# A change to a kernel

A Trainium2 kernel in Tile for eight cores. Each change is traced through the code before it is run; then its result is given, and at the end why.

## The inputs

From the reference program:

~~~python
kernel_name = 'mk_conv_seq_d1_conv_nchw384_r4_a9dfc2'
~~~

The reference program's inputs, by name, type and shape, before any split over the cores:

~~~text
x: bfloat16 [32, 96, 56, 56]
L0_conv_g1: bfloat16 [96]
L0_conv_b1: bfloat16 [96]
L0_conv_w_qkv: bfloat16 [96, 288]
L0_conv_b_qkv: bfloat16 [288]
L0_conv_w_proj: bfloat16 [96, 96]
L0_conv_b_proj: bfloat16 [96]
L0_conv_g2: bfloat16 [96]
L0_conv_b2: bfloat16 [96]
L0_conv_w_fc1: bfloat16 [96, 192]
L0_conv_b_fc1: bfloat16 [192]
L0_conv_w_fc2: bfloat16 [192, 96]
L0_conv_b_fc2: bfloat16 [96]
~~~

## The kernel

This version passes the check below.

~~~python
import numpy as np
import concourse.bass as bass
import concourse.tile as tile
from concourse import mybir
from concourse.libnrt import (
    PhysicalAddress,
    get_dma_mask_from_physical,
    logical_to_physical_core_id,
)
BF = mybir.dt.bfloat16
F32 = mybir.dt.float32
I32 = mybir.dt.int32
ACT = mybir.ActivationFunctionType
ALU = mybir.AluOpType
N_IMG = 4
C = 96
T = 3136
TP = 3584
BT = 392
PRE = "L0_conv_"
def input_shard_spec():
    return {"x": (("core_a", "core_b", "hbm"), None, None, None)}
def _constants():
    eye = np.eye(128, dtype=np.float32)
    center = np.eye(96, dtype=np.float32) - 1.0 / 96.0
    onehot = np.zeros((96, 7), np.float32)
    onehot[:, 3] = 1.0
    hmask = np.zeros((96, 4), np.float32)
    for p in range(96):
        hmask[p, (p // 8) % 4] = 1.0
    mj = np.zeros((96, 3, 64), np.float32)
    mi = np.zeros((96, 3, 4, 49), np.float32)
    reg = np.zeros((3, 49), np.int64)
    for r in range(7):
        for c in range(7):
            reg[0, r * 7 + c] = int(c >= 4)
            reg[1, r * 7 + c] = int(r >= 4)
            reg[2, r * 7 + c] = 2 * int(r >= 4) + int(c >= 4)
    for g in range(3):
        for t in range(3):
            for k in range(4):
                ind = (reg[t] == k).astype(np.float32)
                if not ind.any():
                    continue
                mj[32 * g + k, t, :49] = -100.0 * (1.0 - ind)
                mi[32 * g + k, t, :, :] = ind[None, :]
    return eye, center, onehot, hmask, mj.reshape(96, -1), mi.reshape(96, -1)
def kernel(tc, ins, outs):
    nc = tc.nc
    x_in = ins["x"]
    out = outs[0]
    P = lambda k: ins[PRE + k]
    stage = nc.dram_tensor("stage_in", [7, N_IMG, 2, C, T // 2], BF)
    from contextlib import ExitStack
    with ExitStack() as es:
        es.enter_context(nc.allow_low_precision(reason="bf16 activations"))
        const = es.enter_context(tc.tile_pool(name="const", bufs=1))
        sb = es.enter_context(tc.tile_pool(name="sb", bufs=2))
        dr = es.enter_context(tc.tile_pool(name="dr", bufs=2, space=bass.MemoryType.DRAM))
        psS = es.enter_context(tc.tile_pool(name="psS", bufs=2, space=bass.MemoryType.PSUM))
        psM = es.enter_context(tc.tile_pool(name="psM", bufs=4, space=bass.MemoryType.PSUM))
        def mm_psum(parts=128, cols=512, dt=F32):
            return psM.tile([parts, cols], dt, name="mm", tag="mm")
        xn = []
        for n in range(N_IMG):
            t = sb.tile([C, 56, 56], BF, name="xn")
            nc.sync.dma_start(out=t[:, 0:53, :], in_=x_in[n, :, 3:56, :])
            nc.sync.dma_start(out=t[:, 53:56, :], in_=x_in[n, :, 0:3, :])
            xn.append(t)
        eye, center, onehot, hmask, mj, mi = _constants()
        def const_load(name, arr, dt):
            src = nc.inline_tensor(arr, name=name + "_src")
            t = const.tile(list(arr.shape), dt, name=name)
            nc.gpsimd.dma_start(t[:], src[:])
            return t
        identb = const_load("identb", eye, BF)
        centf = const_load("centf", center, F32)
        oneh = const_load("oneh", onehot, BF)
        hm = const_load("hm", hmask, F32)
        mjt = const_load("mjt", mj, BF)
        mit = const_load("mit", mi, BF)
        def col_load(key, lo, hi):
            t16 = const.tile([hi - lo, 1], BF, name=f"{key}{lo}_h")
            nc.scalar.dma_start(out=t16[:], in_=P(key)[lo:hi].rearrange("(c o) -> c o", o=1))
            t = const.tile([hi - lo, 1], F32, name=f"{key}{lo}_f")
            nc.vector.tensor_copy(out=t[:], in_=t16[:])
            return t16, t
        wqkv_b = const.tile([C, 288], BF, name="wqkv_b")
        nc.scalar.dma_start(out=wqkv_b[:], in_=P("w_qkv")[:, :])
        wp = const.tile([C, C], BF, name="wp")
        nc.scalar.dma_start(out=wp[:], in_=P("w_proj")[:, :])
        w1_b = const.tile([C, 192], BF, name="w1_b")
        nc.scalar.dma_start(out=w1_b[:], in_=P("w_fc1")[:, :])
        w2a = const.tile([128, C], BF, name="w2a")
        nc.scalar.dma_start(out=w2a[:], in_=P("w_fc2")[0:128, :])
        w2b = const.tile([128, 2, C], BF, name="w2b")
        nc.vector.memset(w2b[:], 0.0)
        nc.scalar.dma_start(out=w2b[0:64, 0, :], in_=P("w_fc2")[128:192, :])
        nc.scalar.dma_start(out=w2b[64:128, 1, :], in_=P("w_fc2")[128:192, :])
        g1h, g1 = col_load("g1", 0, 96)
        b1h, b1 = col_load("b1", 0, 96)
        g2h, g2 = col_load("g2", 0, 96)
        b2h, b2 = col_load("b2", 0, 96)
        _, bq = col_load("b_qkv", 0, 96)
        _, bk = col_load("b_qkv", 96, 192)
        _, bv = col_load("b_qkv", 192, 288)
        _, bp = col_load("b_proj", 0, 96)
        _, bf1a = col_load("b_fc1", 0, 128)
        bf1b16 = const.tile([128, 1], BF, name="bf1b16")
        for h in range(2):
            nc.scalar.dma_start(out=bf1b16[64 * h:64 * h + 64, :],
                                in_=P("b_fc1")[128:192].rearrange("(c o) -> c o", o=1))
        _, bf2 = col_load("b_fc2", 0, 96)
        epsc = const.tile([128, 1], F32, name="epsc")
        nc.vector.memset(epsc[:], 1e-5)
        wgf = const.tile([C, 288], F32, name="wgf")
        nc.vector.tensor_scalar(out=wgf[:], in0=wqkv_b[:], scalar1=g1[:], scalar2=None, op0=ALU.mult)
        ps = mm_psum()
        nc.tensor.matmul(ps[0:96, 0:288], lhsT=centf[:], rhs=wgf[:], start=True, stop=True)
        wq = const.tile([C, 96], BF, name="wq")
        nc.vector.tensor_scalar(out=wq[:], in0=ps[0:96, 0:96], scalar1=8 ** -0.5, scalar2=None, op0=ALU.mult)
        wkv = const.tile([C, 192], BF, name="wkv")
        nc.vector.tensor_copy(out=wkv[:], in_=ps[0:96, 96:288])
        w1f = const.tile([C, 192], F32, name="w1f")
        nc.vector.tensor_scalar(out=w1f[:], in0=w1_b[:], scalar1=g2[:], scalar2=None, op0=ALU.mult)
        ps = mm_psum()
        nc.tensor.matmul(ps[0:96, 0:192], lhsT=centf[:], rhs=w1f[:], start=True, stop=True)
        w1 = const.tile([C, 192], BF, name="w1")
        nc.vector.tensor_copy(out=w1[:], in_=ps[0:96, 0:192])
        ps = mm_psum()
        for i in range(3):
            nc.tensor.matmul(ps[0:96, 2 * i:2 * i + 1], lhsT=wqkv_b[:, 96 * i:96 * i + 96], rhs=b1h[:],
                             start=True, stop=True)
        nc.tensor.matmul(ps[0:128, 8:9], lhsT=w1_b[:, 0:128], rhs=b2h[:], start=True, stop=True)
        nc.tensor.matmul(ps[0:64, 10:11], lhsT=w1_b[:, 128:192], rhs=b2h[:], start=True, stop=True)
        nc.tensor.matmul(ps[64:128, 10:11], lhsT=w1_b[:, 128:192], rhs=b2h[:], start=True, stop=True)
        qb = const.tile([C, 1], F32, name="qb")
        nc.vector.tensor_scalar(out=qb[:], in0=ps[0:96, 0:1], scalar1=bq[:], scalar2=8 ** -0.5,
                                op0=ALU.add, op1=ALU.mult)
        kb = const.tile([C, 1], F32, name="kb")
        nc.vector.tensor_scalar(out=kb[:], in0=ps[0:96, 2:3], scalar1=bk[:], scalar2=None, op0=ALU.add)
        vb = const.tile([C, 1], F32, name="vb")
        nc.vector.tensor_scalar(out=vb[:], in0=ps[0:96, 4:5], scalar1=bv[:], scalar2=None, op0=ALU.add)
        fb1a = const.tile([128, 1], F32, name="fb1a")
        nc.vector.tensor_scalar(out=fb1a[:], in0=ps[:, 8:9], scalar1=bf1a[:], scalar2=None, op0=ALU.add)
        fb1b = const.tile([128, 1], F32, name="fb1b")
        nc.vector.tensor_tensor(out=fb1b[:], in0=ps[:, 10:11], in1=bf1b16[:], op=ALU.add)
        wpf = const.tile([C, C], F32, name="wpf")
        nc.vector.tensor_copy(out=wpf[:], in_=wp[:])
        ps = mm_psum()
        nc.tensor.matmul(ps[0:96, 0:1], lhsT=wpf[:], rhs=vb[:], start=True, stop=True)
        pb = const.tile([C, 1], F32, name="pb")
        nc.vector.tensor_scalar(out=pb[:], in0=ps[0:96, 0:1], scalar1=bp[:], scalar2=None, op0=ALU.add)
        NB = 3
        kpads, vbds, pts = [], [], []
        for i in range(NB):
            t = const.tile([C, 8, 64], BF, name=f"kpad{i}")
            nc.gpsimd.memset(t[:], 0.0)
            kpads.append(t)
            t = const.tile([128, 4, 2, 12, 9], BF, name=f"vbd{i}")
            nc.gpsimd.memset(t[:], 0.0)
            nc.gpsimd.memset(t[0:49, :, 0, :, 8:9], 1.0)
            nc.gpsimd.memset(t[64:113, :, 1, :, 8:9], 1.0)
            vbds.append(t)
        NPT = 6
        for i in range(NPT):
            t = const.tile([128, 4 * 196 + 16], BF, name=f"pt{i}")
            nc.gpsimd.memset(t[:, 784:800], 1.0)
            pts.append(t)
        def padded(name, num, cols):
            ts = []
            for i in range(num):
                t = const.tile([C, cols], BF, name=f"{name}{i}")
                nc.gpsimd.memset(t[:, T:cols], 0.0)
                ts.append(t)
            return ts
        xss = padded("xs", 2, T + 16)
        xwp = padded("xw", 3, TP)
        fp = padded("f", 2, TP)
        xs2s = [const.tile([C, T], BF, name=f"xs2_{i}") for i in range(2)]
        qbds = []
        for i in range(2):
            t = const.tile([C, 4, T], BF, name=f"qbd{i}")
            (nc.vector if i == 0 else nc.gpsimd).memset(t[:], 0.0)
            qbds.append(t)
        ones = const.tile([C, 1], BF, name="ones")
        nc.vector.memset(ones[:], 1.0)
        def layernorm(src, dst):
            x2 = sb.tile([C, TP], BF, name="x2")
            nc.vector.tensor_tensor(out=x2[:], in0=src[:], in1=src[:], op=ALU.mult)
            st = mm_psum()
            for part, s in enumerate((src, x2)):
                v = s[:].rearrange("p (a c) -> p c a", c=28)
                for c in range(28):
                    k = part * 28 + c
                    nc.tensor.matmul(st[:, k:k + 1], lhsT=v[:, c, :], rhs=ones[:], start=True, stop=True)
            ms = sb.tile([128, 56], F32, name="ms")
            nc.vector.tensor_scalar(out=ms[:], in0=st[:, 0:56], scalar1=1.0 / 96, scalar2=None, op0=ALU.mult)
            var = sb.tile([128, 28], F32, name="var")
            sq = sb.tile([128, 28], F32, name="sq")
            y = sb.tile([128, 28], F32, name="y")
            nc.vector.tensor_tensor(out=sq[:], in0=ms[:, 0:28], in1=ms[:, 0:28], op=ALU.mult)
            nc.vector.tensor_tensor(out=var[:], in0=ms[:, 28:56], in1=sq[:], op=ALU.subtract)
            nc.vector.tensor_scalar(out=var[:], in0=var[:], scalar1=0.0, scalar2=1e-5, op0=ALU.max, op1=ALU.add)
            nc.vector.tensor_scalar(out=y[:].bitcast(I32), in0=var[:].bitcast(I32), scalar1=1, scalar2=None,
                                    op0=ALU.logical_shift_right)
            nc.vector.tensor_scalar(out=y[:].bitcast(I32), in0=y[:].bitcast(I32), scalar1=-1.0,
                                    scalar2=float(0x5F3759DF), op0=ALU.mult, op1=ALU.add)
            r = sb.tile([128, 28], BF, name="rr")
            for it in range(3):
                nc.vector.tensor_tensor(out=sq[:], in0=y[:], in1=y[:], op=ALU.mult)
                nc.vector.scalar_tensor_tensor(out=sq[:], in0=sq[:], scalar=-0.5, in1=var[:], op0=ALU.mult,
                                               op1=ALU.mult)
                nc.vector.scalar_tensor_tensor(out=(r if it == 2 else y)[:], in0=sq[:], scalar=1.5, in1=y[:],
                                               op0=ALU.add, op1=ALU.mult)
            rd = dr.tile([112, 28], BF, name="rd")
            nc.sync.dma_start(out=rd[:], in_=r[0:112, :])
            rb = sb.tile([C, T], BF, name="rb")
            nc.sync.dma_start(out=rb[:], in_=rd[:].rearrange("a b -> (a b)").partition_broadcast(C))
            yield
            for h in range(2):
                hs = slice(h * 1568, h * 1568 + 1568)
                nc.vector.tensor_tensor(out=dst[:, hs], in0=src[:, hs], in1=rb[:, hs], op=ALU.mult)
                yield
        def permute(n):
            xw = xwp[n % 3]
            d = xw[:, 0:T].rearrange("p (wr wc r c) -> p wr wc r c", wr=8, wc=8, r=7)
            s = xn[n][:].rearrange("p (wr r) c -> p wr r c", r=7)
            for wr in range(8):
                o_ = d[:, wr, 0:7].rearrange("p w r c -> p r w c")
                i_ = s[:, wr, :, 3:52].rearrange("p r (w c) -> p r w c", c=7)
                if n == 0 and wr % 2:
                    nc.vector.tensor_copy(out=o_, in_=i_)
                else:
                    nc.gpsimd.tensor_copy(out=o_, in_=i_)
                if wr % 2:
                    yield
            nc.gpsimd.tensor_copy(out=d[:, :, 7, :, 0:4], in_=s[:, :, :, 52:56])
            nc.gpsimd.tensor_copy(out=d[:, :, 7, :, 4:7], in_=s[:, :, :, 0:3])
            yield
        cnt = {"b": 0, "pt": 0}
        def qproj(n, xs):
            qt = sb.tile([C, T], BF, name="qt")
            for b in range(8):
                ps = mm_psum()
                nc.tensor.matmul(ps[0:96, 0:BT], lhsT=wq[:], rhs=xs[:, b * BT:b * BT + BT], start=True, stop=True)
                nc.vector.tensor_scalar(out=qt[:, b * BT:(b + 1) * BT], in0=ps[0:96, 0:BT], scalar1=qb[:],
                                        scalar2=None, op0=ALU.add)
                if b % 4 == 3:
                    hs = slice((b - 3) * BT, (b + 1) * BT)
                    for r in range(4):
                        for g in range(3):
                            rows = slice(32 * g + 8 * r, 32 * g + 8 * r + 8)
                            nc.sync.dma_start(out=qbds[n % 2][rows, r, hs], in_=qt[rows, hs])
                    yield
        def band(n, wr):
            xw, xs, f, qbd = xwp[n % 3], xss[n % 2], fp[n % 2], qbds[n % 2]
            t0 = wr * BT
            kp = kpads[cnt["b"] % NB]
            vbd = vbds[cnt["b"] % NB]
            cnt["b"] += 1
            ps = mm_psum()
            nc.tensor.matmul(ps[0:96, 0:BT], lhsT=wkv[:, 0:96], rhs=xs[:, t0:t0 + BT], start=True, stop=True)
            nc.vector.tensor_copy(out=kp[:, :, 0:49], in_=ps[0:96, 0:BT].rearrange("p (w j) -> p w j", j=49))
            ps = mm_psum()
            wins = [[(dp * 4 + y), (dp * 4 + 2 + y)] for dp in range(2) for y in range(2)]
            for pr in range(4):
                for w in range(2):
                    win = wins[pr][w]
                    nc.tensor.matmul(ps[64 * w:64 * w + 64, 96 * pr:96 * pr + 96],
                                     lhsT=xs[:, t0 + win * 49:t0 + win * 49 + 64], rhs=wkv[:, 96:192],
                                     start=True, stop=True)
            for w in range(2):
                s = slice(64 * w, 64 * w + 49)
                (nc.vector.tensor_copy if w else nc.scalar.copy)(out=vbd[s, :, w, :, 0:8],
                                      in_=ps[s, 0:384].rearrange("p (a h d) -> p a h d", a=4, h=12))
            ptg = []
            for g in range(3):
                S = psS.tile([128, 2, 512], F32, name="S")
                gs = slice(32 * g, 32 * g + 32)
                for pr in range(4):
                    for w in range(2):
                        win = wins[pr][w]
                        o = S[64 * w:64 * w + 64, pr // 2, (pr % 2) * 196:(pr % 2) * 196 + 196]
                        mt = (1 if wr == 7 else -1) if win < 7 else (2 if wr == 7 else 0)
                        nc.tensor.matmul(o, lhsT=kp[gs, win, :],
                                         rhs=qbd[gs, :, t0 + win * 49:t0 + win * 49 + 49],
                                         start=True, stop=(mt < 0))
                        if mt >= 0:
                            nc.tensor.matmul(o, lhsT=mjt[gs, mt * 64:mt * 64 + 64],
                                             rhs=mit[gs, mt * 196:mt * 196 + 196], start=False, stop=True)
                pt = pts[cnt["pt"] % NPT]
                cnt["pt"] += 1
                nc.scalar.activation(out=pt[:, 0:784].rearrange("p (a c) -> p a c", a=2), in_=S[:, :, 0:392],
                                     func=ACT.Exp)
                ptg.append(pt)
            ps = mm_psum()
            ov = ps[:, 0:432].rearrange("p (a w h e) -> p a w h e", a=2, w=2, h=12)
            for dp in range(2):
                for h in range(12):
                    for y in range(2):
                        pr = dp * 2 + y
                        c0 = pr * 196 + (h % 4) * 49
                        nc.tensor.matmul(ov[64 * y:64 * y + 64, dp, :, h, :],
                                         lhsT=ptg[h // 4][:, c0:c0 + 64], rhs=vbd[:, pr, :, h, :],
                                         start=True, stop=True)
            rs = sb.tile([128, 48], F32, name="rs", bufs=3)
            o2 = ps[:, 0:432].rearrange("p (b e) -> p b e", e=9)
            nc.vector.reciprocal(out=rs[:].rearrange("p (b o) -> p b o", o=1), in_=o2[:, :, 8:9])
            on = sb.tile([128, 4, 96], BF, name="on", bufs=3)
            nc.vector.tensor_tensor(out=on[:].rearrange("p a (h d) -> p (a h) d", d=8), in0=o2[:, :, 0:8],
                                    in1=rs[:].rearrange("p (b o) -> p b o", o=1).to_broadcast([128, 48, 8]),
                                    op=ALU.mult)
            pt_ = mm_psum(128, 512, BF)
            for a in range(4):
                nc.tensor.transpose(pt_[0:96, 128 * a:128 * a + 128], on[:, a, :], identb[:])
            ot = sb.tile([C, BT], BF, name="ot", bufs=3)
            nc.scalar.copy(out=ot[:].rearrange("p (w i) -> p w i", i=49),
                                  in_=pt_[0:96, :].rearrange("p (w i) -> p w i", i=64)[:, :, 0:49])
            ps = mm_psum()
            nc.tensor.matmul(ps[0:96, 0:BT], lhsT=wp[:], rhs=ot[:], start=True, stop=True)
            nc.vector.scalar_tensor_tensor(out=f[:, t0:t0 + BT], in0=ps[0:96, 0:BT], scalar=pb[:],
                                           in1=xw[:, t0:t0 + BT], op0=ALU.add, op1=ALU.add)
        def ln2(n):
            yield from layernorm(fp[n % 2], xs2s[n % 2])
        def mlp(n):
            f, xs2 = fp[n % 2], xs2s[n % 2]
            for half in range(2):
                ow = sb.tile([C, 28, 56], BF, name="ow")
                for bp2 in range(2):
                    t0 = half * 1568 + bp2 * 784
                    hb = mm_psum()
                    h1s = []
                    for k in range(2):
                        ha = mm_psum()
                        nc.tensor.matmul(ha[:, 0:BT], lhsT=w1[:, 0:128], rhs=xs2[:, t0 + k * BT:t0 + k * BT + BT],
                                         start=True, stop=True)
                        nc.tensor.matmul(hb[64 * k:64 * k + 64, 0:BT], lhsT=w1[:, 128:192],
                                         rhs=xs2[:, t0 + k * BT:t0 + k * BT + BT], start=True, stop=True)
                        h1 = sb.tile([128, BT], BF, name="h1", bufs=4)
                        nc.scalar.activation(out=h1[:], in_=ha[:, 0:BT], func=ACT.Gelu, bias=fb1a[:])
                        h1s.append(h1)
                    h2 = sb.tile([128, BT], BF, name="h2", bufs=2)
                    nc.scalar.activation(out=h2[:], in_=hb[:, 0:BT], func=ACT.Gelu, bias=fb1b[:])
                    for k in range(2):
                        tt = t0 + k * BT
                        ps = mm_psum()
                        nc.tensor.matmul(ps[0:96, 0:BT], lhsT=w2a[:], rhs=h1s[k][:], start=True, stop=False)
                        nc.tensor.matmul(ps[0:96, 0:BT], lhsT=w2b[:, k, :], rhs=h2[:], start=False, stop=True)
                        o = sb.tile([C, BT], BF, name="o", bufs=3)
                        nc.vector.scalar_tensor_tensor(out=o[:], in0=ps[0:96, 0:BT], scalar=bf2[:],
                                                       in1=f[:, tt:tt + BT], op0=ALU.add, op1=ALU.add)
                        lr = (bp2 * 2 + k) * 7
                        d = ow[:, lr:lr + 7, :]
                        s = o[:].rearrange("p (w r c) -> p r w c", w=8, r=7)
                        nc.gpsimd.tensor_copy(out=d[:, :, 3:52].rearrange("p r (w c) -> p r w c", c=7),
                                              in_=s[:, :, 0:7, :])
                        nc.gpsimd.tensor_copy(out=d[:, :, 52:56], in_=s[:, :, 7, 0:4])
                        nc.gpsimd.tensor_copy(out=d[:, :, 0:3], in_=s[:, :, 7, 4:7])
                yield n, half, ow
        groups = [list(range(8))]
        tcc = es.enter_context(tc.collective(replica_groups=groups, shared_outs=[stage[:]], sems=2 * N_IMG))
        def rows_out(imgs, half):
            if half == 0:
                return [((0, 28), (3, 31))]
            return [((0, 25), (31, 56)), ((25, 28), (0, 3))]
        def emit_out(n, half, ow):
            ch = n * 2 + half
            if ow is not None:
                for (a0, a1), (i0, i1) in rows_out(n, half):
                    nc.sync.dma_start(out=out[n, :, i0:i1, :], in_=ow[:, a0:a1, :])
            for arm in tc.SwitchCoreId([mybir.EngineType.Pool, mybir.EngineType.SP], n=256):
                rank = arm.logical % 8
                base = arm.logical - rank
                phys = [logical_to_physical_core_id(base + r, arm.node_id_4) for r in range(8)]
                pa = PhysicalAddress.from_phys(phys[0], node_id=arm.node_id_4)
                if rank:
                    if ow is not None:
                        tcc.remote_dma(stage[rank - 1, n, half], ow[:].rearrange("p a b -> p (a b)"),
                                       remote_sem=tcc.sems[ch], pid=pa.pnc, routing_id=pa.rid,
                                       dma_engine_mask=get_dma_mask_from_physical(phys[rank], phys[0]))
                elif ch > 0:
                    if ch == 1:
                        tcc.wait_entry_barrier(synchronizes=[stage[:]])
                    pn, ph = divmod(ch - 1, 2)
                    inc = sum(bin(get_dma_mask_from_physical(phys[r], phys[0])).count("1") for r in range(1, 8))
                    tcc.wait_inc(tcc.sems[ch - 1], inc, acquire=[stage[:, pn, ph]])
                    for (a0, a1), (i0, i1) in rows_out(pn, ph):
                        dst = out[:, :, i0:i1, :].rearrange("(r m) c a b -> m c r (a b)", m=4)[pn, :, 1:8, :]
                        src = stage[:, pn, ph, :, a0 * 56:a1 * 56].rearrange("r c t -> c r t")
                        nc.sync.dma_start(out=dst, in_=src)
        def prep(n):
            yield from permute(n)
            yield from layernorm(xwp[n % 3], xss[n % 2])
            yield from qproj(n, xss[n % 2])
        def drain(g):
            for _ in g:
                pass
        def step(g, k=1):
            for _ in range(k):
                next(g, None)
        with tc.manual_schedule(engines={mybir.EngineType.Activation}):
            drain(prep(0))
            for n in range(N_IMG + 1):
                nxt = prep(n + 1) if n + 1 < N_IMG else iter(())
                l2 = ln2(n - 1) if n else iter(())
                for b in range(8):
                    if n < N_IMG:
                        band(n, b)
                    if b == 0:
                        step(l2)
                    if b == 2:
                        drain(l2)
                    if b == 3 and n:
                        for item in mlp(n - 1):
                            emit_out(*item)
                    step(nxt, 2)
                drain(nxt)
            emit_out(N_IMG, 0, None)
~~~

## The check

Each version is built for the chip and then run in the instruction-level simulator with its race detector on. The run must end, and the outputs must be finite and agree with the reference within bounds. A version can fail by a data race, a semaphore race, a deadlock, NaN or inf, wrong values, a read of memory that it has not written, or a refusal by the build. The simulator fills memory that was never written with NaN and refuses most reads of bytes that still belong to an earlier tile. Tile gives a tile its slot at its first write; tiles of one tag take their slots in the order in which the code first writes them, while other ready work may be reordered; a deadlock over slots is found when the kernel is built. The race detector takes semaphore waits and drains, with what follows from them, as order. Queue order serves between TensorE's matmuls and transposes, except in the row-tile case below; on another engine it does not order a compute instruction's write after an earlier compute instruction's read, whatever the distance. It also counts as data races, when nothing orders them, two engines on one PSUM bank and 32-partition quadrant, reads included; two matmuls from different row tiles of one tiling mode into one bank and quadrant; and two Pool instructions in which different Q7 cores both read or both write the same 16 partitions, the cores being counted from each operand's start partition. A wait on an engine's compute instruction covers its earlier compute instructions. Most reads of SBUF or PSUM bytes last written under another tensor's name are refused, padding included.

## Change 1, to the kernel above

~~~diff
--- before.py
+++ after.py
@@ -185,42 +185,54 @@
             qbds.append(t)
         ones = const.tile([C, 1], BF, name="ones")
         nc.vector.memset(ones[:], 1.0)
-        def layernorm(src, dst):
-            x2 = sb.tile([C, TP], BF, name="x2")
-            nc.vector.tensor_tensor(out=x2[:], in0=src[:], in1=src[:], op=ALU.mult)
+        def layernorm(src, dst, halves):
+            h0, nc_ = halves[0], 14 * len(halves)
+            c0 = h0 * 1568
+            ntok = 112 * nc_
+            w = 128 * nc_
+            x2 = sb.tile([C, TP], BF, name="x2", bufs=1)
+            for k in range(len(halves)):
+                q = slice(c0 + k * (w // len(halves)), c0 + (k + 1) * (w // len(halves)))
+                o = slice(q.start - c0, q.stop - c0)
+                nc.vector.tensor_tensor(out=x2[:, o], in0=src[:, q], in1=src[:, q], op=ALU.mult)
+                yield
             st = mm_psum()
-            for part, s in enumerate((src, x2)):
-                v = s[:].rearrange("p (a c) -> p c a", c=28)
-                for c in range(28):
-                    k = part * 28 + c
+            for part, sv in enumerate((src[:, c0:c0 + w], x2[:, 0:w])):
+                v = sv.rearrange("p (a c) -> p c a", c=nc_)
+                for c in range(nc_):
+                    k = part * nc_ + c
                     nc.tensor.matmul(st[:, k:k + 1], lhsT=v[:, c, :], rhs=ones[:], start=True, stop=True)
+                    if c % 14 == 13:
+                        yield
             ms = sb.tile([128, 56], F32, name="ms")
-            nc.vector.tensor_scalar(out=ms[:], in0=st[:, 0:56], scalar1=1.0 / 96, scalar2=None, op0=ALU.mult)
-            var = sb.tile([128, 28], F32, name="var")
-            sq = sb.tile([128, 28], F32, name="sq")
-            y = sb.tile([128, 28], F32, name="y")
-            nc.vector.tensor_tensor(out=sq[:], in0=ms[:, 0:28], in1=ms[:, 0:28], op=ALU.mult)
-            nc.vector.tensor_tensor(out=var[:], in0=ms[:, 28:56], in1=sq[:], op=ALU.subtract)
-            nc.vector.tensor_scalar(out=var[:], in0=var[:], scalar1=0.0, scalar2=1e-5, op0=ALU.max, op1=ALU.add)
-            nc.vector.tensor_scalar(out=y[:].bitcast(I32), in0=var[:].bitcast(I32), scalar1=1, scalar2=None,
+            nc.vector.tensor_scalar(out=ms[:, 0:2 * nc_], in0=st[:, 0:2 * nc_], scalar1=1.0 / 96, scalar2=None,
+                                    op0=ALU.mult)
+            var = sb.tile([128, 28], F32, name="var")[:, 0:nc_]
+            sq = sb.tile([128, 28], F32, name="sq")[:, 0:nc_]
+            y = sb.tile([128, 28], F32, name="y")[:, 0:nc_]
+            r = sb.tile([128, 28], BF, name="rr")[:, 0:nc_]
+            nc.vector.tensor_tensor(out=sq, in0=ms[:, 0:nc_], in1=ms[:, 0:nc_], op=ALU.mult)
+            nc.vector.tensor_tensor(out=var, in0=ms[:, nc_:2 * nc_], in1=sq, op=ALU.subtract)
+            nc.vector.tensor_scalar(out=var, in0=var, scalar1=0.0, scalar2=1e-5, op0=ALU.max, op1=ALU.add)
+            nc.vector.tensor_scalar(out=y.bitcast(I32), in0=var.bitcast(I32), scalar1=1, scalar2=None,
                                     op0=ALU.logical_shift_right)
-            nc.vector.tensor_scalar(out=y[:].bitcast(I32), in0=y[:].bitcast(I32), scalar1=-1.0,
+            nc.vector.tensor_scalar(out=y.bitcast(I32), in0=y.bitcast(I32), scalar1=-1.0,
                                     scalar2=float(0x5F3759DF), op0=ALU.mult, op1=ALU.add)
-            r = sb.tile([128, 28], BF, name="rr")
             for it in range(3):
-                nc.vector.tensor_tensor(out=sq[:], in0=y[:], in1=y[:], op=ALU.mult)
-                nc.vector.scalar_tensor_tensor(out=sq[:], in0=sq[:], scalar=-0.5, in1=var[:], op0=ALU.mult,
-                                               op1=ALU.mult)
-                nc.vector.scalar_tensor_tensor(out=(r if it == 2 else y)[:], in0=sq[:], scalar=1.5, in1=y[:],
+                nc.vector.tensor_tensor(out=sq, in0=y, in1=y, op=ALU.mult)
+                nc.vector.scalar_tensor_tensor(out=sq, in0=sq, scalar=-0.5, in1=var, op0=ALU.mult, op1=ALU.mult)
+                nc.vector.scalar_tensor_tensor(out=r if it == 2 else y, in0=sq, scalar=1.5, in1=y,
                                                op0=ALU.add, op1=ALU.mult)
-            rd = dr.tile([112, 28], BF, name="rd")
-            nc.sync.dma_start(out=rd[:], in_=r[0:112, :])
+            rd = dr.tile([112, 28], BF, name="rd")[:, 0:nc_]
+            nc.sync.dma_start(out=rd, in_=r[0:112])
             rb = sb.tile([C, T], BF, name="rb")
-            nc.sync.dma_start(out=rb[:], in_=rd[:].rearrange("a b -> (a b)").partition_broadcast(C))
-            yield
-            for h in range(2):
-                hs = slice(h * 1568, h * 1568 + 1568)
-                nc.vector.tensor_tensor(out=dst[:, hs], in0=src[:, hs], in1=rb[:, hs], op=ALU.mult)
+            nc.sync.dma_start(out=rb[:, 0:ntok], in_=rd.unsqueeze(0).to_broadcast([C, 112, nc_]))
+            yield
+            yield
+            for k in range(len(halves)):
+                o = slice(k * 1568, k * 1568 + 1568)
+                q = slice(c0 + k * 1568, c0 + k * 1568 + 1568)
+                nc.vector.tensor_tensor(out=dst[:, q], in0=src[:, q], in1=rb[:, o], op=ALU.mult)
                 yield
         def permute(n):
             xw = xwp[n % 3]
@@ -240,124 +252,139 @@
             yield
         cnt = {"b": 0, "pt": 0}
         def qproj(n, xs):
-            qt = sb.tile([C, T], BF, name="qt")
+            qt = sb.tile([C, T], BF, name="qt", bufs=1)
             for b in range(8):
                 ps = mm_psum()
                 nc.tensor.matmul(ps[0:96, 0:BT], lhsT=wq[:], rhs=xs[:, b * BT:b * BT + BT], start=True, stop=True)
-                nc.vector.tensor_scalar(out=qt[:, b * BT:(b + 1) * BT], in0=ps[0:96, 0:BT], scalar1=qb[:],
-                                        scalar2=None, op0=ALU.add)
+                nc.scalar.activation(out=qt[:, b * BT:(b + 1) * BT], in_=ps[0:96, 0:BT], func=ACT.Identity,
+                                     bias=qb[:])
                 if b % 4 == 3:
                     hs = slice((b - 3) * BT, (b + 1) * BT)
                     for r in range(4):
                         for g in range(3):
                             rows = slice(32 * g + 8 * r, 32 * g + 8 * r + 8)
                             nc.sync.dma_start(out=qbds[n % 2][rows, r, hs], in_=qt[rows, hs])
-                    yield
-        def band(n, wr):
-            xw, xs, f, qbd = xwp[n % 3], xss[n % 2], fp[n % 2], qbds[n % 2]
-            t0 = wr * BT
-            kp = kpads[cnt["b"] % NB]
-            vbd = vbds[cnt["b"] % NB]
-            cnt["b"] += 1
+                yield
+        WINS = [[(dp * 4 + y), (dp * 4 + 2 + y)] for dp in range(2) for y in range(2)]
+        kps, vs, ops, ons, ots, ptg = {}, {}, {}, {}, {}, {}
+        def kv(i):
+            n, wr = divmod(i, 8)
+            xs, t0 = xss[n % 2], wr * BT
+            kp, vbd = kpads[i % NB], vbds[i % NB]
             ps = mm_psum()
             nc.tensor.matmul(ps[0:96, 0:BT], lhsT=wkv[:, 0:96], rhs=xs[:, t0:t0 + BT], start=True, stop=True)
             nc.vector.tensor_copy(out=kp[:, :, 0:49], in_=ps[0:96, 0:BT].rearrange("p (w j) -> p w j", j=49))
             ps = mm_psum()
-            wins = [[(dp * 4 + y), (dp * 4 + 2 + y)] for dp in range(2) for y in range(2)]
             for pr in range(4):
                 for w in range(2):
-                    win = wins[pr][w]
+                    win = WINS[pr][w]
                     nc.tensor.matmul(ps[64 * w:64 * w + 64, 96 * pr:96 * pr + 96],
                                      lhsT=xs[:, t0 + win * 49:t0 + win * 49 + 64], rhs=wkv[:, 96:192],
                                      start=True, stop=True)
             for w in range(2):
                 s = slice(64 * w, 64 * w + 49)
-                (nc.vector.tensor_copy if w else nc.scalar.copy)(out=vbd[s, :, w, :, 0:8],
-                                      in_=ps[s, 0:384].rearrange("p (a h d) -> p a h d", a=4, h=12))
-            ptg = []
-            for g in range(3):
-                S = psS.tile([128, 2, 512], F32, name="S")
-                gs = slice(32 * g, 32 * g + 32)
-                for pr in range(4):
-                    for w in range(2):
-                        win = wins[pr][w]
-                        o = S[64 * w:64 * w + 64, pr // 2, (pr % 2) * 196:(pr % 2) * 196 + 196]
-                        mt = (1 if wr == 7 else -1) if win < 7 else (2 if wr == 7 else 0)
-                        nc.tensor.matmul(o, lhsT=kp[gs, win, :],
-                                         rhs=qbd[gs, :, t0 + win * 49:t0 + win * 49 + 49],
-                                         start=True, stop=(mt < 0))
-                        if mt >= 0:
-                            nc.tensor.matmul(o, lhsT=mjt[gs, mt * 64:mt * 64 + 64],
-                                             rhs=mit[gs, mt * 196:mt * 196 + 196], start=False, stop=True)
-                pt = pts[cnt["pt"] % NPT]
-                cnt["pt"] += 1
-                nc.scalar.activation(out=pt[:, 0:784].rearrange("p (a c) -> p a c", a=2), in_=S[:, :, 0:392],
-                                     func=ACT.Exp)
-                ptg.append(pt)
-            ps = mm_psum()
-            ov = ps[:, 0:432].rearrange("p (a w h e) -> p a w h e", a=2, w=2, h=12)
+                (nc.vector.tensor_copy if w else nc.scalar.copy)(
+                    out=vbd[s, :, w, :, 0:8], in_=ps[s, 0:384].rearrange("p (a h d) -> p a h d", a=4, h=12))
+        def scores(i, g):
+            n, wr = divmod(i, 8)
+            qbd, t0, kp = qbds[n % 2], wr * BT, kpads[i % NB]
+            S = psS.tile([128, 2, 512], F32, name="S")
+            gs = slice(32 * g, 32 * g + 32)
+            for pr in range(4):
+                for w in range(2):
+                    win = WINS[pr][w]
+                    o = S[64 * w:64 * w + 64, pr // 2, (pr % 2) * 196:(pr % 2) * 196 + 196]
+                    mt = (1 if wr == 7 else -1) if win < 7 else (2 if wr == 7 else 0)
+                    nc.tensor.matmul(o, lhsT=kp[gs, win, :], rhs=qbd[gs, :, t0 + win * 49:t0 + win * 49 + 49],
+                                     start=True, stop=(mt < 0))
+                    if mt >= 0:
+                        nc.tensor.matmul(o, lhsT=mjt[gs, mt * 64:mt * 64 + 64],
+                                         rhs=mit[gs, mt * 196:mt * 196 + 196], start=False, stop=True)
+            pt = pts[(3 * i + g) % NPT]
+            nc.scalar.activation(out=pt[:, 0:784].rearrange("p (a c) -> p a c", a=2), in_=S[:, :, 0:392],
+                                 func=ACT.Exp)
+            ptg[i, g] = pt
+        def pv(i, g):
+            if g == 0:
+                ops[i] = mm_psum()
+            ov = ops[i][:, 0:432].rearrange("p (a w h e) -> p a w h e", a=2, w=2, h=12)
             for dp in range(2):
-                for h in range(12):
+                for h in range(4 * g, 4 * g + 4):
                     for y in range(2):
                         pr = dp * 2 + y
                         c0 = pr * 196 + (h % 4) * 49
-                        nc.tensor.matmul(ov[64 * y:64 * y + 64, dp, :, h, :],
-                                         lhsT=ptg[h // 4][:, c0:c0 + 64], rhs=vbd[:, pr, :, h, :],
-                                         start=True, stop=True)
+                        nc.tensor.matmul(ov[64 * y:64 * y + 64, dp, :, h, :], lhsT=ptg[i, g][:, c0:c0 + 64],
+                                         rhs=vbds[i % NB][:, pr, :, h, :], start=True, stop=True)
+        def norm(i):
+            o2 = ops.pop(i)[:, 0:432].rearrange("p (b e) -> p b e", e=9)
             rs = sb.tile([128, 48], F32, name="rs", bufs=3)
-            o2 = ps[:, 0:432].rearrange("p (b e) -> p b e", e=9)
             nc.vector.reciprocal(out=rs[:].rearrange("p (b o) -> p b o", o=1), in_=o2[:, :, 8:9])
             on = sb.tile([128, 4, 96], BF, name="on", bufs=3)
             nc.vector.tensor_tensor(out=on[:].rearrange("p a (h d) -> p (a h) d", d=8), in0=o2[:, :, 0:8],
                                     in1=rs[:].rearrange("p (b o) -> p b o", o=1).to_broadcast([128, 48, 8]),
                                     op=ALU.mult)
+            ons[i] = on
+        def transp(i):
             pt_ = mm_psum(128, 512, BF)
+            on = ons.pop(i)
             for a in range(4):
                 nc.tensor.transpose(pt_[0:96, 128 * a:128 * a + 128], on[:, a, :], identb[:])
             ot = sb.tile([C, BT], BF, name="ot", bufs=3)
             nc.scalar.copy(out=ot[:].rearrange("p (w i) -> p w i", i=49),
-                                  in_=pt_[0:96, :].rearrange("p (w i) -> p w i", i=64)[:, :, 0:49])
+                           in_=pt_[0:96, :].rearrange("p (w i) -> p w i", i=64)[:, :, 0:49])
+            ots[i] = ot
+        def proj(i):
+            n, wr = divmod(i, 8)
+            t0 = wr * BT
             ps = mm_psum()
-            nc.tensor.matmul(ps[0:96, 0:BT], lhsT=wp[:], rhs=ot[:], start=True, stop=True)
-            nc.vector.scalar_tensor_tensor(out=f[:, t0:t0 + BT], in0=ps[0:96, 0:BT], scalar=pb[:],
-                                           in1=xw[:, t0:t0 + BT], op0=ALU.add, op1=ALU.add)
-        def ln2(n):
-            yield from layernorm(fp[n % 2], xs2s[n % 2])
-        def mlp(n):
+            nc.tensor.matmul(ps[0:96, 0:BT], lhsT=wp[:], rhs=ots.pop(i)[:], start=True, stop=True)
+            nc.vector.scalar_tensor_tensor(out=fp[n % 2][:, t0:t0 + BT], in0=ps[0:96, 0:BT], scalar=pb[:],
+                                           in1=xwp[n % 3][:, t0:t0 + BT], op0=ALU.add, op1=ALU.add)
+        def ln2(n, half):
+            yield from layernorm(fp[n % 2], xs2s[n % 2], [half])
+        def mlp(n, half):
             f, xs2 = fp[n % 2], xs2s[n % 2]
-            for half in range(2):
-                ow = sb.tile([C, 28, 56], BF, name="ow")
-                for bp2 in range(2):
-                    t0 = half * 1568 + bp2 * 784
-                    hb = mm_psum()
-                    h1s = []
-                    for k in range(2):
-                        ha = mm_psum()
-                        nc.tensor.matmul(ha[:, 0:BT], lhsT=w1[:, 0:128], rhs=xs2[:, t0 + k * BT:t0 + k * BT + BT],
-                                         start=True, stop=True)
-                        nc.tensor.matmul(hb[64 * k:64 * k + 64, 0:BT], lhsT=w1[:, 128:192],
-                                         rhs=xs2[:, t0 + k * BT:t0 + k * BT + BT], start=True, stop=True)
-                        h1 = sb.tile([128, BT], BF, name="h1", bufs=4)
-                        nc.scalar.activation(out=h1[:], in_=ha[:, 0:BT], func=ACT.Gelu, bias=fb1a[:])
-                        h1s.append(h1)
-                    h2 = sb.tile([128, BT], BF, name="h2", bufs=2)
-                    nc.scalar.activation(out=h2[:], in_=hb[:, 0:BT], func=ACT.Gelu, bias=fb1b[:])
-                    for k in range(2):
-                        tt = t0 + k * BT
-                        ps = mm_psum()
-                        nc.tensor.matmul(ps[0:96, 0:BT], lhsT=w2a[:], rhs=h1s[k][:], start=True, stop=False)
-                        nc.tensor.matmul(ps[0:96, 0:BT], lhsT=w2b[:, k, :], rhs=h2[:], start=False, stop=True)
-                        o = sb.tile([C, BT], BF, name="o", bufs=3)
-                        nc.vector.scalar_tensor_tensor(out=o[:], in0=ps[0:96, 0:BT], scalar=bf2[:],
-                                                       in1=f[:, tt:tt + BT], op0=ALU.add, op1=ALU.add)
-                        lr = (bp2 * 2 + k) * 7
-                        d = ow[:, lr:lr + 7, :]
-                        s = o[:].rearrange("p (w r c) -> p r w c", w=8, r=7)
-                        nc.gpsimd.tensor_copy(out=d[:, :, 3:52].rearrange("p r (w c) -> p r w c", c=7),
-                                              in_=s[:, :, 0:7, :])
-                        nc.gpsimd.tensor_copy(out=d[:, :, 52:56], in_=s[:, :, 7, 0:4])
-                        nc.gpsimd.tensor_copy(out=d[:, :, 0:3], in_=s[:, :, 7, 4:7])
-                yield n, half, ow
+            ow = sb.tile([C, 28, 56], BF, name="ow")
+            h1s, h2s = {}, {}
+            def up(bp2):
+                t0 = half * 1568 + bp2 * 784
+                hb = mm_psum()
+                for k in range(2):
+                    ha = mm_psum()
+                    nc.tensor.matmul(ha[:, 0:BT], lhsT=w1[:, 0:128], rhs=xs2[:, t0 + k * BT:t0 + k * BT + BT],
+                                     start=True, stop=True)
+                    nc.tensor.matmul(hb[64 * k:64 * k + 64, 0:BT], lhsT=w1[:, 128:192],
+                                     rhs=xs2[:, t0 + k * BT:t0 + k * BT + BT], start=True, stop=True)
+                    h1 = sb.tile([128, BT], BF, name="h1", bufs=4)
+                    nc.scalar.activation(out=h1[:], in_=ha[:, 0:BT], func=ACT.Gelu, bias=fb1a[:])
+                    h1s[bp2, k] = h1
+                h2 = sb.tile([128, BT], BF, name="h2", bufs=2)
+                nc.scalar.activation(out=h2[:], in_=hb[:, 0:BT], func=ACT.Gelu, bias=fb1b[:])
+                h2s[bp2] = h2
+            def down(bp2):
+                for k in range(2):
+                    tt = half * 1568 + bp2 * 784 + k * BT
+                    ps = mm_psum()
+                    nc.tensor.matmul(ps[0:96, 0:BT], lhsT=w2a[:], rhs=h1s[bp2, k][:], start=True, stop=False)
+                    nc.tensor.matmul(ps[0:96, 0:BT], lhsT=w2b[:, k, :], rhs=h2s[bp2][:], start=False, stop=True)
+                    o = sb.tile([C, BT], BF, name="o", bufs=3)
+                    nc.vector.scalar_tensor_tensor(out=o[:], in0=ps[0:96, 0:BT], scalar=bf2[:],
+                                                   in1=f[:, tt:tt + BT], op0=ALU.add, op1=ALU.add)
+                    lr = (bp2 * 2 + k) * 7
+                    d = ow[:, lr:lr + 7, :]
+                    sv = o[:].rearrange("p (w r c) -> p r w c", w=8, r=7)
+                    nc.gpsimd.tensor_copy(out=d[:, :, 3:52].rearrange("p r (w c) -> p r w c", c=7),
+                                          in_=sv[:, :, 0:7, :])
+                    nc.gpsimd.tensor_copy(out=d[:, :, 52:56], in_=sv[:, :, 7, 0:4])
+                    nc.gpsimd.tensor_copy(out=d[:, :, 0:3], in_=sv[:, :, 7, 4:7])
+            up(0)
+            yield
+            up(1)
+            yield
+            down(0)
+            yield
+            down(1)
+            emit_out(n, half, ow)
         groups = [list(range(8))]
         tcc = es.enter_context(tc.collective(replica_groups=groups, shared_outs=[stage[:]], sems=2 * N_IMG))
         def rows_out(imgs, half):
@@ -390,8 +417,7 @@
                         src = stage[:, pn, ph, :, a0 * 56:a1 * 56].rearrange("r c t -> c r t")
                         nc.sync.dma_start(out=dst, in_=src)
         def prep(n):
-            yield from permute(n)
-            yield from layernorm(xwp[n % 3], xss[n % 2])
+            yield from layernorm(xwp[n % 3], xss[n % 2], [0, 1])
             yield from qproj(n, xss[n % 2])
         def drain(g):
             for _ in g:
@@ -399,21 +425,56 @@
         def step(g, k=1):
             for _ in range(k):
                 next(g, None)
-        with tc.manual_schedule(engines={mybir.EngineType.Activation}):
+        NBAND = 8 * N_IMG
+        prev_half = []
+        def slot(i, extra):
+            live = i < NBAND
+            if live:
+                scores(i, 0)
+            if i:
+                pv(i - 1, 2)
+                norm(i - 1)
+            if i + 1 < NBAND:
+                kv(i + 1)
+            if live:
+                scores(i, 1)
+            extra()
+            if i:
+                transp(i - 1)
+            if live:
+                pv(i, 0)
+                scores(i, 2)
+            extra()
+            if i:
+                proj(i - 1)
+            if live:
+                pv(i, 1)
+        with tc.manual_schedule(engines={mybir.EngineType.Activation, mybir.EngineType.PE, mybir.EngineType.DVE}):
+            drain(permute(0))
             drain(prep(0))
-            for n in range(N_IMG + 1):
-                nxt = prep(n + 1) if n + 1 < N_IMG else iter(())
-                l2 = ln2(n - 1) if n else iter(())
-                for b in range(8):
-                    if n < N_IMG:
-                        band(n, b)
-                    if b == 0:
-                        step(l2)
-                    if b == 2:
-                        drain(l2)
-                    if b == 3 and n:
-                        for item in mlp(n - 1):
-                            emit_out(*item)
-                    step(nxt, 2)
-                drain(nxt)
+            drain(permute(1))
+            kv(0)
+            nxt = iter(())
+            lns = iter(())
+            for i in range(NBAND + 1):
+                n, b = divmod(i, 8)
+                if b == 0 and n + 1 < N_IMG:
+                    nxt = prep(n + 1)
+                if b == 1 and n + 2 < N_IMG:
+                    drain(permute(n + 2))
+                lns = ln2(n, 0) if b == 5 else ln2(n - 1, 1) if b == 1 and n else lns
+                def extra():
+                    step(nxt)
+                    step(lns)
+                slot(i, extra)
+                if b == 7 and n < N_IMG:
+                    drain(nxt)
+                if b == 4 and n:
+                    drain(lns)
+                    drain(mlp(n - 1, 1))
+                if b == 7 and n < N_IMG:
+                    drain(lns)
+                    drain(mlp(n, 0))
+            drain(ln2(N_IMG - 1, 1))
+            drain(mlp(N_IMG - 1, 1))
             emit_out(N_IMG, 0, None)
~~~

### Trace

1. The hunks, in order.
 - `layernorm(src, dst, halves)`: becomes a finer generator. `x2` drops to `bufs=1`, `st` (tag "mm") stays live over yields, and `src` is read in a window `c0:c0+w`. `ms`, `var`, `sq`, `y`, `rr`, `rd`, `rb` are used in part.
 - `qproj`: `qt` drops to `bufs=1`, its eviction moves to ScalarE `Identity` with a bias, and it yields after each block.
 - `band` splits into `kv`, `scores`, `pv`, `norm`, `transp`, `proj`. `ops[i]` (tag "mm") lives from slot i into slot i+1; `kpads`, `vbds`, `pts` are indexed by i.
 - `ln2` and `mlp` work by half image.
 - `prep` loses `permute`, which the main loop now calls.
 - The main loop becomes `slot(i, extra)`, and `manual_schedule` now also holds PE and DVE.

2. `qproj`. ScalarE reads PSUM and writes a bf16 SBUF tile with a `[96,1]` fp32 bias, which the Trainium skill (ScalarE: Activation LUTs) describes as `func(scale*in+bias)`. `qb` is written during setup. `qt` with one slot: `prep(n+1)` writes it again an image later, after the `qbds` DMAs of the earlier image; those DMAs depend on nothing later. Closed.

3. `kv`/`scores`/`pv` rotation. `kpads[i % 3]`: `kv(i+1)` in slot i rewrites the buffer of band i-2, whose last `scores` was in slot i-2. `vbds[(i+1) % 3]` was last read by `pv(i-2,2)` in slot i-1. `pts[(3i+g) % 6]`: `scores(i,2)` rewrites the buffer of `(i-2,2)`, read in slot i-1. Each reader precedes the writer in program order, so Tile's dependencies point backwards.

4. "mm" slots (4). Could the live tiles exceed four? At b=1, second extra, with n≥1: `st` of `prep`, `st` of `ln2`, `ops[i]` from `pv(i,0)`, plus one temporary (`proj`). That is four. In `mlp` at b=7: `ops[i]`, `hb`, one or two `ha`: at most four. Slots come from a free pool, so the count holds on its own.

5. Yields of `prep(n+1)`, created at b=0 and stepped twice a slot, with `halves=[0,1]`.
 - Steps 1, 2 (b=0): two `x2` multiplies.
 - Steps 3, 4 (b=1): `st` part 0, columns 0–13 and 14–27.
 - Steps 5, 6 (b=2): part 1, the matmuls that read `x2`.
 - Step 7 (b=3): statistics and `rb`; step 8: the empty yield.
 - Steps 9, 10 (b=4): the `dst` writes.
 `kv(8(n+1))` runs in slot b=7, after step 10, so `xs` is ready. `scores` of the next image follows `drain(nxt)`. Closed.

6. `x2` with `bufs=1`: can two generators need it together?
 - `lns = ln2(n, 0)` at b=5: `prep` read its `x2` for the last time at b=2. No overlap.
 - `ln2(n - 1, 1)` at b=1 for n≥1: first at i=9 (n=1), where `nxt = prep(2)` was made at i=8. In the first `extra()` of slot 9, `step(nxt)` is step 3 and `step(lns)` is the first step of `ln2(0,1)`: `nc.vector.tensor_tensor(out=x2[:, o], ...)` on a new `x2`.
 The only slot belongs to `prep(2)`'s `x2`, whose last readers are the TensorE matmuls of steps 5 and 6, traced in slot 10. So the DVE write at i=9 needs a release that later program text provides.

7. Can TensorE reach step 6 while DVE is held there? `manual_schedule` names PE and DVE, so both keep the traced order.
 - DVE stands at the `ln2(0,1)` multiply. Everything traced later on DVE waits behind it: the `proj(8)` eviction, `norm(9)`, the `kv(11)` copies.
 - TensorE goes on in slot 9: `transp(8)` uses `on` from `norm(8)`, earlier on DVE; `pv(9,0)`, `scores(9,2)`; `proj(8)` writes an "mm" tile that DVE must evict.
 - Slot 10: `scores(10,0)`, `pv(9,2)`, then `kv(11)` needing "mm" slots while `st`, `ops[9]` and the `proj(8)` tile are all held by undone DVE or PE work. If it passes that point, `transp(9)` reads `ons[9]`, written by `norm(9)` on DVE behind the held multiply.
 - Step 6 is in the second `extra()` of slot 10, after `transp(9)`.
 Hence DVE waits for PE's step 6, PE step 6 stands behind `transp(9)`, and `transp(9)` waits for DVE's `norm(9)`. This is a cycle in the traced order, independent of timing. Tile finds a slot deadlock when it builds.

8. Does an earlier line break the cycle? The old `x2` had two buffers, and one `prep` plus one `ln2` would have fitted; the new line says `bufs=1`. `drain(lns)` comes at b=4 and `drain(nxt)` at b=7, both after the blocked write. For n=0 no `ln2(n-1,1)` exists, so i=9 is the first trip to reach it.

9. `layernorm` window for one half: `w = 128 * 14 = 1792`, while a half has 1568 tokens. For `ln2(0,0)` at i=5, first extra, the multiply reads `fp0[:, 0:1792]`. Columns 1568:1960 are written by `proj(4)`, which stands after the second extra of slot 5. `padded` clears only `T:cols`, from 3136 up. So at n=0, columns 1568:1792 are unwritten when read: a second fault, which would show in the simulator if the build finished. For half 1 the window is 1568:3360, inside TP=3584 and covered by the memset.

10. `mlp` halves. `down` reads `fp[n % 2]` over its half, written by `proj` before; for half 0 at b=7 the bands 0–3 are long done. `h1` has four buffers and four tiles are live. `emit_out` keeps its order n, half, so the semaphores are used as before. `permute(n+2)` at b=1 writes `xwp[(n+2) % 3]`, last read by `proj(8n-1)` in slot 8n, b=0. Closed.

11. Operands: `rd.unsqueeze(0).to_broadcast([C, 112, nc_])` gives a leading stride of 0 and rows of `nc_`, and a DMA source may repeat. SBUF use falls with the smaller `x2` and `qt`.

12. Weighing. Two faults stand: the uninitialised `fp0` read, seen only in the simulator, and the slot cycle on `x2`, which holds on every schedule and is met while the kernel is built. The forecast is therefore a deadlock found at the build, with the single `x2` slot wanted by `ln2(0,1)` at i=9 while `prep(2)` still holds it.

Verdict before the run: it deadlocks (chance of passing: 3 in 100).

### Result

The version deadlocked.

~~~text
concourse.bass_interp.DeadlockException: Deadlock detected!
Tile x2_2003 (needed by I-2004, InstTensorTensor from kernel.py::197) is waiting for a slot of tag 'x2' (without tag= or offset=, a tile's tag is its name) of pool 'sb' (bufs=1); all of that tag's slots are held by x2_1865.
Tile mm_2119 (needed by I-2120, InstMatmult from kernel.py::275) is waiting for a slot of tag 'mm' (without tag= or offset=, a tile's tag is its name) of pool 'psM' (bufs=4); all of that tag's slots are held by mm_1988, mm_2012, mm_2054, mm_2069.
If the tiles on a line above must be live at the same time, raise bufs= for their tag or give some of them another tag.
Core 0, ins I-2071, InstTensorScalarPtr from kernel.py::341 deadlocked waiting for instruction I-2004, InstTensorTensor from kernel.py::197 to start in instruction I-2071
Core 0, ins I-2116, InstReciprocal from kernel.py::321 deadlocked waiting for instruction I-2071, InstTensorScalarPtr from kernel.py::341 to start in instruction I-2116
Core 0, ins I-2118, InstTensorTensor from kernel.py::323 deadlocked waiting for instruction I-2116, InstReciprocal from kernel.py::321 to complete in instruction I-2118
Core 0, ins I-2121, InstTensorCopy from kernel.py::276 deadlocked waiting for instruction I-2120, InstMatmult from kernel.py::275 to complete in instruction I-2121
Core 0, ins I-2121, InstTensorCopy from kernel.py::276 deadlocked waiting for instruction I-2118, InstTensorTensor from kernel.py::323 to start in instruction I-2121
Core 0, ins I-2123, InstMatmult from kernel.py::281 deadlocked waiting for instruction I-2120, InstMatmult from kernel.py::275 to start in instruction I-2123
Core 0, ins I-2124, InstMatmult from kernel.py::281 deadlocked waiting for instruction I-2120, InstMatmult from kernel.py::275 to start in instruction I-2124
Core 0, ins I-2124, InstMatmult from kernel.py::281 deadlocked waiting for instruction I-2123, InstMatmult from kernel.py::281 to start in instruction I-2124
[cut]
~~~

## Trying a fix

Steps 6 and 7 found it: x2_2003, needed by I-2004, is the `ln2(0,1)` tile; x2_1865 is the `prep(2)` tile holding the slot. `bufs=1` set it off; two live tiles need two slots. Step 9's unwritten read of `fp0` is cured by starting half 0 after `proj(4)`.

~~~diff
--- before.py
+++ after.py
@@ -191,5 +191,5 @@
             ntok = 112 * nc_
             w = 128 * nc_
-            x2 = sb.tile([C, TP], BF, name="x2", bufs=1)
+            x2 = sb.tile([C, TP], BF, name="x2", bufs=2)
             for k in range(len(halves)):
                 q = slice(c0 + k * (w // len(halves)), c0 + (k + 1) * (w // len(halves)))
@@ -463,5 +463,5 @@
                 if b == 1 and n + 2 < N_IMG:
                     drain(permute(n + 2))
-                lns = ln2(n, 0) if b == 5 else ln2(n - 1, 1) if b == 1 and n else lns
+                lns = ln2(n, 0) if b == 6 else ln2(n - 1, 1) if b == 1 and n else lns
                 def extra():
                     step(nxt)
~~~

Two `x2` tiles are the most alive at once, so the cycle opens. The "mm" count peaks at four in slot b=1: two `st`, `ops[i]` and the `proj` tile. Starting at b=6, half 0 reads columns up to 1792 after `proj(4)` wrote 1568:1960, and b=7 still drains it. SBUF needs no more than the passing kernel, since `qt` keeps one buffer. The remaining risk is a fault at run time that the build failure hid, such as the broadcast load of `rb`. Chance of passing: 83 in 100.

The patched version passed the check.

The run confirms that the two patched lines together pass; it was not run on a chip, and neither line was run alone. The patch cures the slot cycle. It gives up the saving of one `x2` buffer and the start of half 0 in slot b=5. Half 0 still squares 224 columns of the next half; another place to mend is the window, `w = 128 * nc_`, with `st` and the statistics cut to 112 partitions.

## Why change 1 failed

Tile's slot rule decides it: a tile takes its slot at its first write, so with one buffer that write waits for the last reader of the tile before it. `manual_schedule` holds PE and DVE to the traced order. A reader traced after the waiting write deadlocks only if it cannot be reached without that write. Here PE cannot reach its last reads of the `prep(2)` tile, because `kv(11)`, traced before the last of them, needs an "mm" slot that only DVE work behind the held multiply, or still later work, can free. Before the change `x2` had two slots for one `prep` and one `ln2`, and PE and DVE were not held.

On a chip. The build stops while the instructions are being ordered, so no program exists and nothing reaches a chip.

The trace in hindsight. The forecast was right, decided by steps 6 and 7, which hold.

Step 7 follows two ways for PE to stop, `kv(11)` and `transp(9)`; the message settles that PE stopped at the first matmul of `kv(11)`. Step 7 names three held "mm" tiles; the fourth is the `ln2(0,1)` `st`, mm_2054, a tile that step 4 counts.

Step 9's second fault was never shown by a run, as the build of the failing version stopped first; the code gives the same for `fp1`. The patched version lacks it for both, since `ln2(n,0)` now starts at b=6, after the band that fills those columns.

To carry over. When a buffer count is cut and generators are interleaved on engines held to program order, list which tiles of that tag are live across yields, and check that each release can be reached without the next tile's first write or anything queued behind it. A release traced earlier is the simple way to be sure; one traced later on another held engine is safe only if nothing on its way waits for the held write.
